# A change to a kernel

A Trainium2 kernel in Tile for eight cores. Each change is traced through the code before it is run; then its result is given, and at the end why.

## The reference

~~~python
import numpy as np
import jax
import jax.numpy as jnp
def _softmax(x, axis=-1):
    return jax.nn.softmax(x, axis=axis)
def _gelu(x):
    return jax.nn.gelu(x, approximate=True)
def _silu(x):
    return jax.nn.silu(x)
def _sigmoid(x):
    return jax.nn.sigmoid(x)
def _layernorm(x, axis=-1, eps=1e-05):
    m = jnp.mean(x, axis=axis, keepdims=True)
    v = jnp.var(x, axis=axis, keepdims=True)
    return (x - m) / jnp.sqrt(v + eps)
def _scatter_add(tgt, idx, src, axis=0):
    return tgt.at[idx].add(src)
def _segment_sum(src, seg, n):
    return jax.ops.segment_sum(src, seg, n)
kernel_name = 'mk_xattn_seq_d1_seqx_r4_dbc7b7'
def setup_float32(seed: int=0):
    np.random.seed(seed)
    _w = jnp.asarray
    def _rec_inputs():
        import jax
        import jax.numpy as jnp
        _rk = jax.random.key(0)
        x = -0.0001233 + 1 * jax.random.normal(jax.random.fold_in(_rk, 1), (16, 128, 320), jnp.float32)
        _lenS = 128 - jax.random.randint(jax.random.fold_in(_rk, 7), (16,), 0, max(1, 128 // 4) + 1, jnp.int32)
        _lenS2 = 128 - jax.random.randint(jax.random.fold_in(_rk, 8), (16,), 0, max(1, 128 // 4) + 1, jnp.int32)
        _ctx_2048P = jax.random.normal(jax.random.fold_in(_rk, 11), (16, 16, 512), jnp.float32)
        _ctx_2048c = jax.random.dirichlet(jax.random.fold_in(_rk, 511), 0.3 * jnp.ones((16,), jnp.float32), (16, 128))
        _ctx_2048t = jnp.einsum('bsk,bkd->bsd', _ctx_2048c, _ctx_2048P)
        _ctx_2048t = _ctx_2048t * jax.lax.rsqrt(jnp.mean(jnp.square(_ctx_2048t)) + 1e-12) * 0.953939
        ctx_2048 = 0.00266749 + 0.998873 * (_ctx_2048t + 0.3 * jax.random.normal(jax.random.fold_in(_rk, 611), (16, 128, 512), jnp.float32))
        return (x, ctx_2048)
    x, ctx_2048 = _rec_inputs()
    def _L0_xattn_setup():
        import jax, jax.numpy as jnp
        import numpy as np
        B, S, C = (2, 1024, 320)
        CA = 512
        HEADS = 20
        HD = C // HEADS
        N_TXT, N_OBJ, N_OTH, N_IP = (77, 4, 4, 16)
        SCALE_OBJ = SCALE_OTH = SCALE_IP = 1.0
        RESCALE = 1.0
        def _heads(x):
            b, l, _ = x.shape
            return x.reshape(b, l, HEADS, HD).transpose(0, 2, 1, 3)
        def _merge(x):
            b, h, l, d = x.shape
            return x.transpose(0, 2, 1, 3).reshape(b, l, h * d)
        def _sdpa(q, k, v):
            scale = 1.0 / np.sqrt(HD).astype(np.float32)
            s = jnp.einsum('bhqd,bhkd->bhqk', q, k) * scale
            p = jax.nn.softmax(s, axis=-1)
            return jnp.einsum('bhqk,bhkd->bhqd', p, v)
        key = jax.random.key(0)
        ks = jax.random.split(key, 16)
        g = lambda k, shp, fan: jax.random.normal(k, shp, jnp.float32) / np.sqrt(fan).astype(np.float32)
        return {'hidden_states': jax.random.normal(ks[0], (B, S, C), jnp.float32), 'encoder_hidden_states': jax.random.normal(ks[1], (B, N_TXT + N_OBJ + N_OTH + N_IP, CA), jnp.float32), 'to_q_w': g(ks[2], (C, C), C), 'to_k_w': g(ks[3], (CA, C), CA), 'to_v_w': g(ks[4], (CA, C), CA), 'to_k_object_w': g(ks[5], (CA, C), CA), 'to_v_object_w': g(ks[6], (CA, C), CA), 'to_k_others_w': g(ks[7], (CA, C), CA), 'to_v_others_w': g(ks[8], (CA, C), CA), 'to_k_ip_w': g(ks[9], (CA, C), CA), 'to_v_ip_w': g(ks[10], (CA, C), CA), 'to_out_w': g(ks[11], (C, C), C), 'to_out_b': jnp.zeros((C,), jnp.float32)}
    _L0_xattn_all = _L0_xattn_setup()
    _L0_xattn_in = {k: v for k, v in _L0_xattn_all.items() if k in ('to_q_w', 'to_k_w', 'to_v_w', 'to_k_object_w', 'to_v_object_w', 'to_k_others_w', 'to_v_others_w', 'to_k_ip_w', 'to_v_ip_w', 'to_out_w', 'to_out_b')}
    del _L0_xattn_all
    return {'x': x, 'ctx_2048': ctx_2048, 'L0_xattn_to_q_w': _L0_xattn_in['to_q_w'], 'L0_xattn_to_k_w': _L0_xattn_in['to_k_w'], 'L0_xattn_to_v_w': _L0_xattn_in['to_v_w'], 'L0_xattn_to_k_object_w': _L0_xattn_in['to_k_object_w'], 'L0_xattn_to_v_object_w': _L0_xattn_in['to_v_object_w'], 'L0_xattn_to_k_others_w': _L0_xattn_in['to_k_others_w'], 'L0_xattn_to_v_others_w': _L0_xattn_in['to_v_others_w'], 'L0_xattn_to_k_ip_w': _L0_xattn_in['to_k_ip_w'], 'L0_xattn_to_v_ip_w': _L0_xattn_in['to_v_ip_w'], 'L0_xattn_to_out_w': _L0_xattn_in['to_out_w'], 'L0_xattn_to_out_b': _L0_xattn_in['to_out_b']}
def reference_float32(x, ctx_2048, L0_xattn_to_q_w, L0_xattn_to_k_w, L0_xattn_to_v_w, L0_xattn_to_k_object_w, L0_xattn_to_v_object_w, L0_xattn_to_k_others_w, L0_xattn_to_v_others_w, L0_xattn_to_k_ip_w, L0_xattn_to_v_ip_w, L0_xattn_to_out_w, L0_xattn_to_out_b):
    import jax
    import jax.numpy as jnp
    def _L0_xattn_ref(hidden_states, encoder_hidden_states, to_q_w, to_k_w, to_v_w, to_k_object_w, to_v_object_w, to_k_others_w, to_v_others_w, to_k_ip_w, to_v_ip_w, to_out_w, to_out_b):
        import jax, jax.numpy as jnp
        import numpy as np
        B, S, C = (2, 1024, 320)
        CA = 512
        HEADS = 20
        HD = C // HEADS
        N_TXT, N_OBJ, N_OTH, N_IP = (77, 4, 4, 16)
        SCALE_OBJ = SCALE_OTH = SCALE_IP = 1.0
        RESCALE = 1.0
        def _heads(x):
            b, l, _ = x.shape
            return x.reshape(b, l, HEADS, HD).transpose(0, 2, 1, 3)
        def _merge(x):
            b, h, l, d = x.shape
            return x.transpose(0, 2, 1, 3).reshape(b, l, h * d)
        def _sdpa(q, k, v):
            scale = 1.0 / np.sqrt(HD).astype(np.float32)
            s = jnp.einsum('bhqd,bhkd->bhqk', q, k) * scale
            p = jax.nn.softmax(s, axis=-1)
            return jnp.einsum('bhqk,bhkd->bhqd', p, v)
        residual = hidden_states
        end = N_TXT
        ehs_txt = encoder_hidden_states[:, :end]
        ehs_obj = encoder_hidden_states[:, end:end + N_OBJ]
        ehs_oth = encoder_hidden_states[:, end + N_OBJ:end + N_OBJ + N_OTH]
        ehs_ip = encoder_hidden_states[:, end + N_OBJ + N_OTH:]
        q = _heads(hidden_states @ to_q_w)
        h_txt = _sdpa(q, _heads(ehs_txt @ to_k_w), _heads(ehs_txt @ to_v_w))
        h_obj = _sdpa(q, _heads(ehs_obj @ to_k_object_w), _heads(ehs_obj @ to_v_object_w))
        h_oth = _sdpa(q, _heads(ehs_oth @ to_k_others_w), _heads(ehs_oth @ to_v_others_w))
        h_ip = _sdpa(q, _heads(ehs_ip @ to_k_ip_w), _heads(ehs_ip @ to_v_ip_w))
        out = _merge(h_txt) + SCALE_OBJ * _merge(h_obj) + SCALE_OTH * _merge(h_oth) + SCALE_IP * _merge(h_ip)
        out = out @ to_out_w + to_out_b
        out = (out + residual) / RESCALE
        return out
    x = _L0_xattn_ref(x, ctx_2048, L0_xattn_to_q_w, L0_xattn_to_k_w, L0_xattn_to_v_w, L0_xattn_to_k_object_w, L0_xattn_to_v_object_w, L0_xattn_to_k_others_w, L0_xattn_to_v_others_w, L0_xattn_to_k_ip_w, L0_xattn_to_v_ip_w, L0_xattn_to_out_w, L0_xattn_to_out_b)
    return x
_drawn_inputs = setup_float32
def setup_float32(seed=0):
    import zlib
    import numpy as np
    out = dict(_drawn_inputs(seed))
    spreads = {'L0_xattn_to_out_b': (0.0, 0.1)}
    factors = {}
    for name, (base, spread) in spreads.items():
        noise = np.random.default_rng([zlib.crc32(name.encode()), seed]).standard_normal(out[name].shape)
        drawn = base * np.exp(spread * noise) if base else spread * noise
        out[name] = jnp.asarray(drawn.astype(out[name].dtype))
    for name, factor in factors.items():
        out[name] = (out[name] * factor).astype(out[name].dtype)
    return out
def setup_inputs():
    return {k: jnp.asarray(v).astype(jnp.bfloat16) for k, v in setup_float32(0).items()}
def reference(**inputs):
    out = reference_float32(**{k: v.astype(jnp.float32) for k, v in inputs.items()})
    return jax.tree.map(lambda v: v.astype(jnp.bfloat16), out)
~~~

## The kernel

This version passes the check below.

~~~python
import concourse.bass as bass
from concourse import mybir
from concourse.libnrt import (
    PhysicalAddress,
    get_dma_mask_from_physical,
    logical_to_physical_core_id,
)
BF = mybir.dt.bfloat16
F32 = mybir.dt.float32
I32 = mybir.dt.int32
U32 = mybir.dt.uint32
AF = mybir.ActivationFunctionType
ALU = mybir.AluOpType
AX = mybir.AxisListType
ET = mybir.EngineType
ALL = [list(range(8))]
MESH = ("core_a", "core_b", "hbm")
LO = [0, 77, 120, 124, 128]
SMALL = ["L0_xattn_to_k_object_w", "L0_xattn_to_k_others_w",
         "L0_xattn_to_v_object_w", "L0_xattn_to_v_others_w"]
def _tiles():
    out = []
    for g in (0, 1):
        out.append([[(j, 2 * g + ii, e, 8 * j + 2 * (2 * g + ii) + e, 4 * j + 2 * ii + e)
                     for j in (0, 1) for e in (0, 1)] for ii in (0, 1)])
    out.append([[(2, 2 + ii, e, 16 + 2 * ii + e, 2 * ii + e) for e in (0, 1)] for ii in (0, 1)])
    return out
TILES = _tiles()
def input_shard_spec():
    spec = {"x": (MESH, None, None)}
    for n in SMALL:
        spec[n] = (None, MESH)
    return spec
def kernel(tc, ins, outs):
    nc = tc.nc
    out = outs[0]
    x, ctx = ins["x"], ins["ctx_2048"]
    W = {k: ins["L0_xattn_" + k] for k in
         ("to_q_w", "to_k_w", "to_v_w", "to_k_ip_w", "to_v_ip_w", "to_out_w", "to_out_b")}
    with tc.manual_schedule(), \
            tc.tile_pool(name="c", bufs=1) as cp, tc.tile_pool(name="w", bufs=4) as wp, \
            tc.tile_pool(name="z", bufs=8, space=bass.MemoryType.PSUM) as zp:
        T = lambda name, shape, dt=BF: cp.tile([128] + shape, dt, name=name)
        Z = lambda shape, dt=F32: zp.tile([128] + shape, dt, tag="z", name="z")
        ctxs = T("ctxs", [512])
        nc.scalar.dma_start(out=ctxs[:], in_=ctx[:, 77:85, :])
        wsm = T("wsm", [4, 4, 40])
        for m, n in enumerate(SMALL):
            [nc.sync, nc.scalar][m % 2].dma_start(out=wsm[:, m], in_=ins[n].rearrange("(p j) d -> p j d", j=4))
        pid = nc.sync.partition_id()
        ct = T("ct", [2, 512])
        nc.sync.dma_start(out=ct[:], in_=ctx[bass.ds(pid * 2, 2), :, :].rearrange("b t c -> t b c"))
        xs = T("xs", [2, 320])
        nc.scalar.dma_start(out=xs[:], in_=x.rearrange("b t c -> t b c"))
        wq = cp.tile([80, 4, 320], BF, name="wq")
        nc.scalar.dma_start(out=wq[:], in_=W["to_q_w"].rearrange("(p j) d -> p j d", j=4))
        wkt, wki, wvt, wvi = [T(n, [4, 320]) for n in ("to_k_w", "to_k_ip_w", "to_v_w", "to_v_ip_w")]
        def loadw(t, name):
            nc.sync.dma_start(out=t[:], in_=W[name].rearrange("(p j) d -> p j d", j=4))
        loadw(wkt, "to_k_w")
        loadw(wki, "to_k_ip_w")
        warm = T("warm", [1], F32)
        nc.gpsimd.memset(warm[:], 0.0)
        pmf = T("pmf", [128], I32)
        nc.gpsimd.iota(pmf[:], [[-1, 128]], base=0, channel_multiplier=1)
        nc.scalar.activation(warm[:], warm[:], AF.Exp)
        wz = T("wz", [512])
        nc.vector.memset(wz[:].bitcast(U32), 0)
        wps = Z([512])
        def spin(n, cols=512):
            for _ in range(n):
                nc.tensor.matmul(wps[:, 0:cols], wz[:, 0:128], wz[:, 0:cols], start=True, stop=True)
        kvs = T("kvs", [2, 2, 320])
        nc.vector.memset(kvs[:].rearrange("p a b c -> p (a b c)").bitcast(U32), 0)
        ident = T("ident", [128])
        nc.vector.tensor_scalar(ident[:], pmf[:], 0, None, op0=ALU.is_equal)
        pidx = pmf[:, 0:1]
        pb = T("pb", [2], I32)
        nc.vector.tensor_scalar(pb[:, 0:1], pidx, 4, None, op0=ALU.bitwise_and)
        nc.vector.tensor_scalar(pb[:, 1:2], pidx, 16, None, op0=ALU.bitwise_and)
        msk = T("msk", [4], F32)
        nc.vector.tensor_scalar(msk[:, 0:1], pb[:, 0:1], 0, None, op0=ALU.is_equal)
        nc.vector.tensor_scalar(msk[:, 1:2], pb[:, 0:1], 4, None, op0=ALU.is_equal)
        nc.vector.tensor_scalar(msk[:, 2:3], pb[:, 1:2], 0, None, op0=ALU.is_equal)
        nc.vector.tensor_scalar(msk[:, 3:4], pb[:, 1:2], 16, None, op0=ALU.is_equal)
        cti = T("cti", [4, 2, 128])
        nc.vector.memset(cti[:].rearrange("p a b c -> p (a b c)").bitcast(U32), 0)
        vb = T("vb", [2, 20, 4, 16])
        nc.vector.memset(vb[:].rearrange("p a b c d -> p (a b c d)").bitcast(U32), 0)
        on = T("on", [2, 3, 4, 128])
        nc.gpsimd.memset(on[:, :, 2, :, 64:128], 0.0)
        ot = T("ot", [2, 3, 128])
        nc.gpsimd.memset(ot[64:128, :, 2], 1.0)
        gat = T("gat", [8, 2, 320])
        ctsT = T("ctsT", [4, 128])
        ctT = T("ctT", [4, 2, 77])
        xt = cp.tile([80, 4, 2, 128], BF, name="xt")
        spin(5)
        tp = Z([4, 128], BF)
        for j in range(4):
            nc.tensor.transpose(tp[:, j], ctxs[:, j::4], ident[:])
        nc.vector.tensor_copy(ctsT[:], tp[:])
        ge = T("ge", [5], F32)
        for s, lo in enumerate(LO):
            nc.vector.tensor_scalar(ge[:, s:s + 1], pidx, lo, None, op0=ALU.is_ge)
        seg = T("seg", [4], F32)
        nc.vector.tensor_tensor(seg[:], ge[:, 0:4], ge[:, 1:5], op=ALU.subtract)
        segb = T("segb", [4])
        nc.vector.tensor_copy(segb[:], seg[:])
        spin(2)
        sp = Z([4, 40])
        for j in range(4):
            nc.tensor.matmul(sp[:], ctsT[:, j], wsm[:, :, j], start=j == 0, stop=j == 3)
        stmp = T("stmp", [2, 40], F32)
        ssb = T("ssb", [2, 40])
        nc.vector.tensor_scalar(stmp[:], sp[:, 0::2], msk[:, 0:1], None, op0=ALU.mult)
        nc.vector.scalar_tensor_tensor(ssb[:], sp[:, 1::2], msk[:, 1:2], stmp[:],
                                       op0=ALU.mult, op1=ALU.add)
        with tc.collective(replica_groups=ALL, shared_outs=[kvs[:]], sems=1) as cc:
            tot = 0
            for w in (0, 1):
                tot += cc.remote_dma_broadcast_einops(
                    kvs[120:128, w].rearrange("q b (R d) -> q b R d", R=8), ssb[:, w],
                    remote_sem=cc.sems[0], rearrange="R (S b q) d -> S q b R d",
                    sizes={"b": 2, "q": 8})
            cc.wait_inc(cc.sems[0], tot, acquire=[kvs[:]])
        nc.vector.tensor_copy(wvt[:, 0, 0:1], ssb[:, 0, 0:1])
        loadw(wvt, "to_v_w")
        loadw(wvi, "to_v_ip_w")
        wo = T("wo", [3, 320])
        for j in (0, 1):
            nc.sync.dma_start(out=wo[64 * j:64 * j + 64, 0:2],
                              in_=W["to_out_w"][128 * j:128 * j + 128].rearrange("(g r) c -> r g c", g=2))
        nc.sync.dma_start(out=wo[0:64, 2], in_=W["to_out_w"][256:320])
        nc.sync.dma_start(out=wo[64:65, 2], in_=W["to_out_b"][:].unsqueeze(0))
        for b in (0, 1):
            xp = Z([4, 128], BF)
            for j in range(4):
                nc.tensor.transpose(xp[0:80, j], xs[:, b, j::4], ident[:])
            nc.scalar.copy(xt[:, :, b], xp[0:80])
        spin(1)
        for b in (0, 1):
            tp = Z([4, 128], BF)
            for j in range(4):
                nc.tensor.transpose(tp[:, j], ct[:, b, j::4], ident[:])
            nc.vector.tensor_copy(ctT[:, :, b], tp[:, :, 0:77])
            nc.scalar.copy(cti[:, :, b, 77:120], tp[:, :, 85:128])
        qT = T("qT", [3, 2, 128])
        kT = T("kT", [3, 2, 128])
        ke = [[T("ke%d%d" % (j, e), [2, 128]) for e in (0, 1)] for j in range(3)]
        for j in range(3):
            lo = min(128 * j, 192)
            qp = Z([2, 128])
            for c in range(4):
                nc.tensor.matmul(qp[:], wq[:, c, lo:lo + 128], xt[:, c], start=c == 0, stop=c == 3)
            nc.scalar.copy(qT[:, j], qp[:])
        kps = [Z([2, 128]) for j in range(3)]
        for w, rhs, lo_, hi_ in ((wkt, ctT[:], 0, 77), (wki, cti[:, :, :, 77:120], 77, 120)):
            for j in range(3):
                lo = min(128 * j, 192)
                for c in range(4):
                    nc.tensor.matmul(kps[j][:, :, lo_:hi_], w[:, c, lo:lo + 128], rhs[:, c],
                                     start=c == 0, stop=c == 3)
        for s, (wv, lhs) in enumerate(((wvt, ctT), (wvi, cti))):
            m = 77 if s == 0 else 128
            vps = []
            for b in (0, 1):
                vp = Z([20, 16])
                for c in range(4):
                    nc.tensor.matmul(vp[0:m], lhs[:, c, b, 0:m], wv[:, c], start=c == 0, stop=c == 3)
                vps.append(vp)
            if s == 0:
                for j in range(3):
                    lo = min(128 * j, 192)
                    for b in (0, 1):
                        nc.tensor.matmul(kps[j][:, b, 120:128], kvs[:, 0, b, lo:lo + 128], ident[:, 120:128],
                                         start=True, stop=True)
                    nc.scalar.copy(kT[:, j], kps[j][:])
                    for e in (0, 1):
                        nc.vector.tensor_scalar(ke[j][e][:], kT[:, j], msk[:, 2 + e:3 + e], None, op0=ALU.mult)
            for b in (0, 1):
                [nc.vector.tensor_copy, nc.scalar.copy][b](vb[0:m, b, :, s], vps[b][0:m])
        for b in (0, 1):
            for s in (2, 3):
                nc.gpsimd.tensor_scalar(vb[96:128, b, :, s],
                                        kvs[96:128, 1, b].rearrange("p (h d) -> p h d", d=16),
                                        seg[96:128, s:s + 1], None, op0=ALU.mult)
        steps = [(b, g) for b in (0, 1) for g in range(3)]
        pt = {}
        osb = T("osb", [2, 320])
        def scores(n):
            b, g = steps[n]
            st = [Z([4, 128]) for ii in (0, 1)]
            m = len(TILES[g][0])
            pt[n] = wp.tile([128, 2, 4, 128], BF, tag="pt", name="pt")
            for k in range(m):
                for ii in (0, 1):
                    j, i, e, h, slot = TILES[g][ii][k]
                    r = slice(32 * i, 32 * i + 32)
                    nc.tensor.matmul(st[ii][:, k], ke[j][e][r, b], qT[r, j, b], start=True, stop=True)
            for ii in (0, 1):
                nc.scalar.activation(pt[n][:, ii, 0:m], st[ii][:, 0:m], AF.Exp, scale=0.25)
        def pv(n):
            b, g = steps[n]
            m = 2 * len(TILES[g][0])
            lt = Z([8, 4])
            heads = [(ii, k) + TILES[g][ii][k][3:] for ii in (0, 1) for k in range(m // 2)]
            for ii, k, h, slot in heads:
                nc.tensor.matmul(lt[:, slot], pt[n][:, ii, k], segb[:], start=True, stop=True)
            rl = wp.tile([128, 8, 4], F32, tag="rl", name="rl")
            nc.vector.reciprocal(rl[:, 0:m], lt[:, 0:m])
            o = Z([8, 4, 16])
            for ii, k, h, slot in heads:
                nc.tensor.matmul(o[:, slot], pt[n][:, ii, k], vb[:, b, h], start=True, stop=True)
            nc.vector.tensor_tensor(
                on[:, b, g, :, 0:16 * m].rearrange("p s (h d) -> p h s d", d=16), o[:, 0:m],
                rl[:, 0:m].unsqueeze(3).broadcast_to([128, m, 4, 16]), op=ALU.mult)
        def comb(n):
            b, g = steps[n]
            op = Z([128])
            for s in range(4):
                nc.tensor.matmul(op[:], on[:, b, g, s], ident[:], start=s == 0, stop=s == 3)
            m = 128 if g < 2 else 64
            nc.scalar.copy(ot[0:m, b, g], op[0:m])
        def proj(b):
            fp = Z([320])
            nc.tensor.matmul(fp[:], ident[:], xs[:, b], start=True, stop=False)
            for g in range(3):
                m = 128 if g < 2 else 65
                nc.tensor.matmul(fp[:], ot[0:m, b, g], wo[0:m, g], start=False, stop=g == 2)
            nc.vector.tensor_copy(osb[:, b], fp[:])
        scores(0)
        scores(1)
        pv(0)
        scores(2)
        pv(1)
        comb(0)
        scores(3)
        pv(2)
        comb(1)
        scores(4)
        pv(3)
        comb(2)
        scores(5)
        proj(0)
        pv(4)
        comb(3)
        pv(5)
        comb(4)
        comb(5)
        proj(1)
        with tc.collective(replica_groups=ALL, shared_outs=[gat[:]], sems=4) as cc:
            for arm in tc.SwitchCoreId([ET.Pool], n=128):
                rank = arm.logical % 8
                phys = lambda r: logical_to_physical_core_id(arm.logical - rank + r, arm.node_id_4)
                dst = phys(0)
                pa_ = PhysicalAddress.from_phys(dst, node_id=arm.node_id_4)
                for b in (0, 1):
                    if rank:
                        cc.remote_dma(gat[:, rank, b], osb[:, b], remote_sem=cc.sems[2 * b + rank // 4],
                                      dma_engine_mask=get_dma_mask_from_physical(phys(rank), dst),
                                      pid=pa_.pnc, routing_id=pa_.rid)
                if rank == 0:
                    cc.wait_entry_barrier(synchronizes=[gat[:]])
                    for b in (0, 1):
                        for f, ranks in enumerate((range(1, 4), range(4, 8))):
                            n = sum(bin(get_dma_mask_from_physical(phys(r), dst)).count("1") for r in ranks)
                            cc.wait_inc(cc.sems[2 * b + f], n, acquire=[gat[:, ranks[0]:ranks[-1] + 1, b]])
        ov = out[:, :, :].rearrange("(r b) t c -> b t r c", b=2)
        with tc.If(pid == 0):
            for b in (0, 1):
                nc.sync.dma_start(out=ov[b][:, 0], in_=osb[:, b])
                for lo, hi in ((1, 4), (4, 8)):
                    nc.sync.dma_start(out=ov[b][:, lo:hi], in_=gat[:, lo:hi, b])
~~~

## The check

Each version is built for the chip and then run in the instruction-level simulator with its race detector on. The run must end, and the outputs must be finite and agree with the reference within bounds. A version can fail by a data race, a semaphore race, a deadlock, NaN or inf, wrong values, a read of memory that it has not written, or a refusal by the build. The simulator fills memory that was never written with NaN and refuses most reads of bytes that still belong to an earlier tile. Tile gives a tile its slot at its first write; tiles of one tag take their slots in the order in which the code first writes them, while other ready work may be reordered; a deadlock over slots is found when the kernel is built.

## Change 1, to the kernel above

~~~diff
--- before.py
+++ after.py
@@ -39,9 +39,13 @@
          ("to_q_w", "to_k_w", "to_v_w", "to_k_ip_w", "to_v_ip_w", "to_out_w", "to_out_b")}
     with tc.manual_schedule(), \
             tc.tile_pool(name="c", bufs=1) as cp, tc.tile_pool(name="w", bufs=4) as wp, \
-            tc.tile_pool(name="z", bufs=8, space=bass.MemoryType.PSUM) as zp:
+            tc.tile_pool(name="zs", bufs=4, space=bass.MemoryType.PSUM) as zs, \
+            tc.tile_pool(name="zo", bufs=2, space=bass.MemoryType.PSUM) as zo, \
+            tc.tile_pool(name="zm", bufs=2, space=bass.MemoryType.PSUM) as zm:
         T = lambda name, shape, dt=BF: cp.tile([128] + shape, dt, name=name)
-        Z = lambda shape, dt=F32: zp.tile([128] + shape, dt, tag="z", name="z")
+        S = lambda shape, dt=F32: zs.tile([128] + shape, dt, tag="s", name="s")
+        O = lambda shape, dt=F32: zo.tile([128] + shape, dt, tag="o", name="o")
+        M = lambda shape, dt=F32: zm.tile([128] + shape, dt, tag="m", name="m")
         ctxs = T("ctxs", [512])
         nc.scalar.dma_start(out=ctxs[:], in_=ctx[:, 77:85, :])
         wsm = T("wsm", [4, 4, 40])
@@ -66,7 +70,7 @@
         nc.scalar.activation(warm[:], warm[:], AF.Exp)
         wz = T("wz", [512])
         nc.vector.memset(wz[:].bitcast(U32), 0)
-        wps = Z([512])
+        wps = M([512])
         def spin(n, cols=512):
             for _ in range(n):
                 nc.tensor.matmul(wps[:, 0:cols], wz[:, 0:128], wz[:, 0:cols], start=True, stop=True)
@@ -96,7 +100,7 @@
         ctT = T("ctT", [4, 2, 77])
         xt = cp.tile([80, 4, 2, 128], BF, name="xt")
         spin(5)
-        tp = Z([4, 128], BF)
+        tp = O([4, 128], BF)
         for j in range(4):
             nc.tensor.transpose(tp[:, j], ctxs[:, j::4], ident[:])
         nc.vector.tensor_copy(ctsT[:], tp[:])
@@ -108,7 +112,7 @@
         segb = T("segb", [4])
         nc.vector.tensor_copy(segb[:], seg[:])
         spin(2)
-        sp = Z([4, 40])
+        sp = O([4, 40])
         for j in range(4):
             nc.tensor.matmul(sp[:], ctsT[:, j], wsm[:, :, j], start=j == 0, stop=j == 3)
         stmp = T("stmp", [2, 40], F32)
@@ -134,13 +138,13 @@
         nc.sync.dma_start(out=wo[0:64, 2], in_=W["to_out_w"][256:320])
         nc.sync.dma_start(out=wo[64:65, 2], in_=W["to_out_b"][:].unsqueeze(0))
         for b in (0, 1):
-            xp = Z([4, 128], BF)
+            xp = S([4, 128], BF)
             for j in range(4):
                 nc.tensor.transpose(xp[0:80, j], xs[:, b, j::4], ident[:])
             nc.scalar.copy(xt[:, :, b], xp[0:80])
         spin(1)
         for b in (0, 1):
-            tp = Z([4, 128], BF)
+            tp = S([4, 128], BF)
             for j in range(4):
                 nc.tensor.transpose(tp[:, j], ct[:, b, j::4], ident[:])
             nc.vector.tensor_copy(ctT[:, :, b], tp[:, :, 0:77])
@@ -150,66 +154,60 @@
         ke = [[T("ke%d%d" % (j, e), [2, 128]) for e in (0, 1)] for j in range(3)]
         for j in range(3):
             lo = min(128 * j, 192)
-            qp = Z([2, 128])
+            qp = [O, O, M][j]([2, 128])
             for c in range(4):
                 nc.tensor.matmul(qp[:], wq[:, c, lo:lo + 128], xt[:, c], start=c == 0, stop=c == 3)
             nc.scalar.copy(qT[:, j], qp[:])
-        kps = [Z([2, 128]) for j in range(3)]
+        kps = [S([2, 128]) for j in range(3)]
         for w, rhs, lo_, hi_ in ((wkt, ctT[:], 0, 77), (wki, cti[:, :, :, 77:120], 77, 120)):
             for j in range(3):
                 lo = min(128 * j, 192)
                 for c in range(4):
                     nc.tensor.matmul(kps[j][:, :, lo_:hi_], w[:, c, lo:lo + 128], rhs[:, c],
                                      start=c == 0, stop=c == 3)
-        for s, (wv, lhs) in enumerate(((wvt, ctT), (wvi, cti))):
+        for j in range(3):
+            lo = min(128 * j, 192)
+            for b in (0, 1):
+                nc.tensor.matmul(kps[j][:, b, 120:128], kvs[:, 0, b, lo:lo + 128], ident[:, 120:128],
+                                 start=True, stop=True)
+            nc.scalar.copy(kT[:, j], kps[j][:])
+            if j < 2:
+                for e in (0, 1):
+                    nc.vector.tensor_scalar(ke[j][e][:], kT[:, j], msk[:, 2 + e:3 + e], None, op0=ALU.mult)
+        def vproj(s, b, ring, evac):
             m = 77 if s == 0 else 128
-            vps = []
-            for b in (0, 1):
-                vp = Z([20, 16])
-                for c in range(4):
-                    nc.tensor.matmul(vp[0:m], lhs[:, c, b, 0:m], wv[:, c], start=c == 0, stop=c == 3)
-                vps.append(vp)
-            if s == 0:
-                for j in range(3):
-                    lo = min(128 * j, 192)
-                    for b in (0, 1):
-                        nc.tensor.matmul(kps[j][:, b, 120:128], kvs[:, 0, b, lo:lo + 128], ident[:, 120:128],
-                                         start=True, stop=True)
-                    nc.scalar.copy(kT[:, j], kps[j][:])
-                    for e in (0, 1):
-                        nc.vector.tensor_scalar(ke[j][e][:], kT[:, j], msk[:, 2 + e:3 + e], None, op0=ALU.mult)
-            for b in (0, 1):
-                [nc.vector.tensor_copy, nc.scalar.copy][b](vb[0:m, b, :, s], vps[b][0:m])
-        for b in (0, 1):
-            for s in (2, 3):
-                nc.gpsimd.tensor_scalar(vb[96:128, b, :, s],
-                                        kvs[96:128, 1, b].rearrange("p (h d) -> p h d", d=16),
-                                        seg[96:128, s:s + 1], None, op0=ALU.mult)
+            vp = ring([20, 16])
+            for c in range(4):
+                nc.tensor.matmul(vp[0:m], [ctT, cti][s][:, c, b, 0:m], [wvt, wvi][s][:, c],
+                                 start=c == 0, stop=c == 3)
+            evac(vb[0:m, b, :, s], vp[0:m])
         steps = [(b, g) for b in (0, 1) for g in range(3)]
-        pt = {}
+        pt, st = {}, {}
         osb = T("osb", [2, 320])
         def scores(n):
             b, g = steps[n]
-            st = [Z([4, 128]) for ii in (0, 1)]
             m = len(TILES[g][0])
-            pt[n] = wp.tile([128, 2, 4, 128], BF, tag="pt", name="pt")
+            st[n] = [S([4, 128]) for ii in (0, 1)]
             for k in range(m):
                 for ii in (0, 1):
                     j, i, e, h, slot = TILES[g][ii][k]
                     r = slice(32 * i, 32 * i + 32)
-                    nc.tensor.matmul(st[ii][:, k], ke[j][e][r, b], qT[r, j, b], start=True, stop=True)
+                    nc.tensor.matmul(st[n][ii][:, k], ke[j][e][r, b], qT[r, j, b], start=True, stop=True)
+        def expo(n):
+            m = len(TILES[steps[n][1]][0])
+            pt[n] = wp.tile([128, 2, 4, 128], BF, tag="pt", name="pt")
             for ii in (0, 1):
-                nc.scalar.activation(pt[n][:, ii, 0:m], st[ii][:, 0:m], AF.Exp, scale=0.25)
+                nc.scalar.activation(pt[n][:, ii, 0:m], st[n][ii][:, 0:m], AF.Exp, scale=0.25)
         def pv(n):
             b, g = steps[n]
             m = 2 * len(TILES[g][0])
-            lt = Z([8, 4])
+            lt = M([8, 4])
             heads = [(ii, k) + TILES[g][ii][k][3:] for ii in (0, 1) for k in range(m // 2)]
             for ii, k, h, slot in heads:
                 nc.tensor.matmul(lt[:, slot], pt[n][:, ii, k], segb[:], start=True, stop=True)
             rl = wp.tile([128, 8, 4], F32, tag="rl", name="rl")
             nc.vector.reciprocal(rl[:, 0:m], lt[:, 0:m])
-            o = Z([8, 4, 16])
+            o = O([8, 4, 16])
             for ii, k, h, slot in heads:
                 nc.tensor.matmul(o[:, slot], pt[n][:, ii, k], vb[:, b, h], start=True, stop=True)
             nc.vector.tensor_tensor(
@@ -217,38 +215,52 @@
                 rl[:, 0:m].unsqueeze(3).broadcast_to([128, m, 4, 16]), op=ALU.mult)
         def comb(n):
             b, g = steps[n]
-            op = Z([128])
+            op = M([128])
             for s in range(4):
                 nc.tensor.matmul(op[:], on[:, b, g, s], ident[:], start=s == 0, stop=s == 3)
             m = 128 if g < 2 else 64
             nc.scalar.copy(ot[0:m, b, g], op[0:m])
-        def proj(b):
-            fp = Z([320])
-            nc.tensor.matmul(fp[:], ident[:], xs[:, b], start=True, stop=False)
-            for g in range(3):
-                m = 128 if g < 2 else 65
-                nc.tensor.matmul(fp[:], ot[0:m, b, g], wo[0:m, g], start=False, stop=g == 2)
-            nc.vector.tensor_copy(osb[:, b], fp[:])
+        def proj(b, ring):
+            fp = [ring([160]) for c in (0, 1)]
+            for c in (0, 1):
+                cs = slice(160 * c, 160 * c + 160)
+                nc.tensor.matmul(fp[c][:], ident[:], xs[:, b, cs], start=True, stop=False)
+                for g in range(3):
+                    m = 128 if g < 2 else 65
+                    nc.tensor.matmul(fp[c][:], ot[0:m, b, g], wo[0:m, g, cs], start=False, stop=g == 2)
+                [nc.vector.tensor_copy, nc.scalar.copy][c](osb[:, b, cs], fp[c][:])
+        vproj(0, 0, O, nc.vector.tensor_copy)
         scores(0)
+        expo(0)
+        vproj(1, 0, O, nc.vector.tensor_copy)
+        for e in (0, 1):
+            nc.vector.tensor_scalar(ke[2][e][:], kT[:, 2], msk[:, 2 + e:3 + e], None, op0=ALU.mult)
         scores(1)
+        expo(1)
+        vproj(0, 1, M, nc.vector.tensor_copy)
         pv(0)
         scores(2)
+        expo(2)
+        vproj(1, 1, M, nc.vector.tensor_copy)
         pv(1)
+        scores(3)
+        expo(3)
         comb(0)
-        scores(3)
         pv(2)
+        scores(4)
+        expo(4)
         comb(1)
-        scores(4)
         pv(3)
+        scores(5)
+        expo(5)
         comb(2)
-        scores(5)
-        proj(0)
+        proj(0, M)
         pv(4)
         comb(3)
         pv(5)
         comb(4)
         comb(5)
-        proj(1)
+        proj(1, M)
         with tc.collective(replica_groups=ALL, shared_outs=[gat[:]], sems=4) as cc:
             for arm in tc.SwitchCoreId([ET.Pool], n=128):
                 rank = arm.logical % 8
~~~

### Trace

1. The diff by hunks.
 - Pools: `zp` (8 PSUM slots, tag "z") becomes `zs` 4, `zo` 2 and `zm` 2, with helpers `S`, `O` and `M`.
 - `wps` goes to `M`; the first `tp` and `sp` go to `O`.
 - `xp` and the `ct` transposes go to `S`.
 - `qp` goes to `O, O, M`; `kps` goes to `S`.
 - The V loop is replaced. The `kvs` key matmuls, `kT` and `ke` for j < 2 move before V; `vproj(s, b, ring, evac)` holds the V projections.
 - The `for s in (2, 3)` loop of `nc.gpsimd.tensor_scalar` on `vb[96:128, b, :, s]` is deleted.
 - `scores` splits into `scores` and `expo`, with a dict `st`.
 - `lt` goes to `M`, `o` to `O`, `op` to `M`; `proj` uses two 160-column tiles from a ring.
 - The final sequence is reordered, and `ke[2]` is written after `vproj(1, 0, ...)`.

2. PSUM size. Slots are 4 + 2 + 2 = 8, one bank each. The largest tiles are `S([4, 128])` and `O([8, 4, 16])`, each 512 fp32 = 2048 bytes, which is one bank. The Trainium skill's PSUM page gives 8 banks of 2 KiB per partition, so the sum fits exactly. `vp` is 320 fp32 = 1280 bytes and `fp[c]` is 640 bytes; both fit.

3. Ring `S`. Is there a cycle? First writes: xp0, xp1, tp0, tp1 take slots 0 to 3. `kps` 0, 1, 2 take slots 0, 1, 2 after the ScalarE copies into `xt` and the two copies out of tp0. `scores(0)` takes slots 3 and 0: slot 3 needs tp1's readers, and slot 0 needs `nc.scalar.copy(kT[:, 0], kps[0][:])`, all written earlier in the code. `scores(1)` takes 1 and 2, after the `kT` copies of j = 1, 2. `scores(2)` takes 3 and 0 and needs `expo(0)`, emitted before it. `scores(3)` needs `expo(1)`, `scores(4)` needs `expo(2)`, and `scores(5)` needs `expo(3)`. Each is emitted before its dependent, so every wait points backward in program order.

4. Ring `O`: tp and sp (slots 0, 1), qp0, qp1, vproj(0,0), vproj(1,0), then o of pv(0) to pv(5). pv(0)'s `o` takes slot 0, last held by vproj(0,0), whose `nc.vector.tensor_copy` is earlier. pv(2) needs pv(0)'s `tensor_tensor`, also earlier. No cycle.

5. Ring `M`: `wps` holds slot 0 through `spin(5)`, `spin(2)` and `spin(1)`. The last spin precedes `qp`. qp2 takes slot 1; vproj(0,1) takes slot 0 after `wps` is done with. Then lt0, vproj(1,1), lt1, op0, lt2, op1, lt3 and op2 follow in first-write order, each in a slot whose holder's reader is earlier in the code. `proj(0, M)` takes both slots, so its two tiles need lt3's reciprocal and the `ot` copy of comb(2) done; both are earlier. lt4 and op3 need at most the VectorE copy of `fp[0]`, the ScalarE copy of `fp[1]` and lt4's reciprocal, all earlier too. lt5 and op4 come next, then op5, then `proj(1, M)`; every holder's reader is earlier. The slot-deadlock question closes for all three rings.

6. Accumulation flags. Does any `start=True` ruin an open group? In `kps[j]`, columns 0:77 finish their c loop before columns 77:120 begin, and the `kvs` matmuls at 120:128 come last with single-matmul groups. The skill's PSUM page says `first_mm` clears bits and leaves data, so finished columns survive. In `proj`, `fp[0]` and `fp[1]` are in different banks and each group is closed before the next opens. Sound.

7. `ke` order. `TILES[0]` and `TILES[1]` use j in (0, 1), so `scores(0)` and `scores(1)` read `ke[0]` and `ke[1]`, written inside the `if j < 2` loop. `scores(2)` is g = 2 with j = 2, and `ke[2][e]` is written just before `scores(1)`. `scores(3)` is b = 1, g = 0, using the same tiles' b = 1 halves. All are written before the first read.

8. `proj` operands. `osb[:, b, cs]` with `cs` 0:160 by VectorE and 160:320 by ScalarE covers all 320 columns. `proj(0)` follows comb(0), comb(1) and comb(2), so `ot[:, 0, 0:3]` is complete; row 64 of g = 2 is the memset 1.0 meeting the bias row of `wo`. `proj(1)` follows comb(3), comb(4) and comb(5). The collective then reads `osb` after both writers as tile dependencies. Engine legality: ScalarE and VectorE may read PSUM, and `ring` tiles are touched by no GpSimd instruction.

9. `vb` writers. Which lines fill `vb[:, b, :, s]` for each s?
 - `nc.vector.memset(vb[:]...)` fills all with 0.
 - `vproj(0, b, ...)` writes s = 0 on rows 0:77: four matmuls over c = 0..3, then one copy.
 - `vproj(1, b, ...)` writes s = 1 on rows 0:128.
 - The calls are vproj(0,0), vproj(1,0), vproj(0,1), vproj(1,1). No call has s = 2 or 3, and `[ctT, cti][s]` admits only 0 and 1.
 - The former writer of s = 2, 3, `nc.gpsimd.tensor_scalar(vb[96:128, b, :, s], kvs[96:128, 1, b]..., seg[96:128, s:s + 1], ...)`, appears only as minus lines. No plus line in any later hunk restores it, and the lines between hunks are unchanged.
 So `vb[:, :, :, 2:4]` stays zero through every pv.

10. Consequence, followed by hand for pv(0), b = 0, head 0, slot 0. `lt[:, 0]` from `segb` still has four positive denominators, including rows 120:124 and 124:128 through the `kvs[:, 0]` keys in `kps[j][:, b, 120:128]`. The reciprocal is finite. `o[:, 0, 2, :]` and `o[:, 0, 3, :]` are products with zero weights, thus 0. Then `on[:, b, g, 2:4]` is 0, and `comb` sums four segments of which two contribute nothing. The same holds for b = 1 and g = 2, on every core.

11. Size of the loss. The reference adds `SCALE_OBJ * _merge(h_obj) + SCALE_OTH * _merge(h_oth)` with scales 1.0. Each is a softmax average over only 4 value rows, with values of order 1, so each averages to roughly half a unit. `to_out_w` is normalised by sqrt(320) and keeps that order. The missing part is a large fraction of a unit beside a residual of unit size, far above bf16 rounding.

12. Does anything fail before that? Unwritten reads: `vb` is fully written by the memset, so zero is read, not NaN. `kvs[:, 1]` is still delivered and acquired but now has no reader; its wait `cc.wait_inc(cc.sems[0], tot, acquire=[kvs[:]])` still guards `kvs[:, 0]`, so counts are unaffected. The final collective's semaphores and counts are unchanged.

13. Weighing. Rings, flags, operand rules and waits trace clean. The one fault is certain on every schedule: the object and other value rows never reach `vb`, so two of four attention terms are dropped and the output is finite but off by a large amount. The forecast is wrong values at the comparison.

Verdict before the run: it gives wrong values (chance of passing: 3 in 100).

### Result

The version gave wrong values.

~~~text
AssertionError: relative error 6.421239e-01 > 2e-2
assert 0.6421239019506786 < 0.02
~~~

## Trying a fix

Step 9 found this fault: `vb[:, :, :, 2:4]` keeps its memset zeros, which gives the relative error 6.421239e-01 against the bound 2e-2. A repair must supply the masked `kvs[:, 1]` rows for s = 2 and 3 before `pv` reads them in `vb`.

~~~diff
--- before.py
+++ after.py
@@ -182,4 +182,9 @@
                                  start=c == 0, stop=c == 3)
             evac(vb[0:m, b, :, s], vp[0:m])
+        for b in (0, 1):
+            for s in (2, 3):
+                nc.gpsimd.tensor_scalar(vb[96:128, b, :, s],
+                                        kvs[96:128, 1, b].rearrange("p (h d) -> p h d", d=16),
+                                        seg[96:128, s:s + 1], None, op0=ALU.mult)
         steps = [(b, g) for b in (0, 1) for g in range(3)]
         pt, st = {}, {}
~~~

The four GpSimd writes again put the object and other value rows into `vb`, ahead of every `pv`. They read `kvs`, so they wait for the broadcast's count, and they touch no PSUM. Their columns are disjoint from those of `vproj`, and no tile or slot is added. The remaining risk is a second fault in the reordered rings or the split `proj` that the wrong values hid; the code shows none. Chance of passing: 94 in 100.

The patched version passed the check.

The pass confirms that the four restored GpSimd writes are enough for the values, with the three rings, the early key path and the split `proj` all kept; the patched version was not run on a chip. The patch cures the fault and gives up no part of the change. The restored order is a true data dependence: `pv` reads what these writes and the broadcast deliver. Another place for the loop was not tested.

## Why change 1 failed

The rule comes from the code: each segment of `vb` needs a writer of its values, because the memset supplies only zeros. Before the change, `vproj`'s predecessor wrote s = 0 and 1, and the `nc.gpsimd.tensor_scalar` loop that stood right after it wrote s = 2 and 3 ahead of every `pv`.

A chip would give the same wrong result, since the missing writes are in the program itself (not run on a chip).

The trace in hindsight. The forecast was right. Step 9 decided it, by listing every writer of `vb`; step 10 carried the result to `comb`. The slot count of step 5 holds on a recount. Step 2's list of the largest tiles leaves out `wps`, since `M([512])` is also 512 fp32, or 2048 bytes; it fits one bank, so the conclusion of that step stands. The size in step 11 was an estimate, and the measured error settles that the loss is large. The failing run reached the comparison, which settles the slot question of steps 3 to 5 for that version. The patched version adds no tile to the rings, and its pass bears out steps 6 to 8 within the check's bounds.

To carry over. When a rewrite replaces a loop by a helper with explicit calls, list every slice the old lines wrote and find its new writer; a buffer zeroed beforehand hides a lost writer as finite wrong values.
